# A change to a kernel

A Trainium2 kernel in raw Bass. Each change is traced through the code before it is run; then its result is given, and at the end why.

## The inputs

From the reference program:

~~~python
kernel_name = 'mk_gnn_resnorm_d2_gnn_r8_7613c3'
~~~

The reference program's inputs, by name, type and shape:

~~~text
x: float32 [12500, 32]
src: int32 [212500]
dst: int32 [212500]
edge_attr_32: float32 [212500, 32]
edge_type_86: int32 [212500]
L0_gnn_W1: float32 [96, 64]
L0_gnn_b1: float32 [64]
L0_gnn_W2: float32 [64, 32]
L0_gnn_b2: float32 [32]
L1_gnn_weight: float32 [16, 32, 32]
L1_gnn_w_comp: float32 [86, 16]
L1_gnn_self_loop_weight: float32 [32, 32]
L1_gnn_A1_w: float32 [32, 32]
L1_gnn_A1_b: float32 [32]
L1_gnn_A2_w: float32 [32, 32]
L1_gnn_A2_b: float32 [32]
L1_gnn_rel_emb: float32 [86, 32]
~~~

## The kernel

This version passes the check below. Parts that the changes do not touch are left out, as marked.

~~~python
from contextlib import ExitStack
import numpy as np
import concourse.bass as bass
from concourse import mybir
P = 128
N_NODES, N_EDGES = 12500, 212500
F = 32
HID = 64
BASES = 16
STREAMS = 4
LEN = 512
TILES = LEN // P
SLOTS = STREAMS * TILES
STEPS = -(-N_EDGES // (STREAMS * LEN))
STEPS += -STEPS % 8
STREAM = STEPS * LEN
EDGES = STREAMS * STREAM
ROW = EDGES // P
NODE_COLS = -(-N_NODES // P)
NODES = P * NODE_COLS
CHUNK = 14
CHUNKS = NODE_COLS // CHUNK
GROUPS = [(a, min(a + 4, CHUNK)) for a in range(0, CHUNK, 4)]
SHIFT = 16384
SEARCH = 11
SEARCHES = (NODE_COLS + 1) // SEARCH
HALVES = [(0, 1024), (1024, ROW)]
PARTS = 3
KCH = BASES // 4
BIG = 3.0e38
EPS = 1e-5
PRE = 8
C_BANK = [(2, 3, 6)[n % 3] for n in range(SLOTS - 1)] + [3]
C_FREE = [max(m for m in range(-SLOTS, n) if C_BANK[m % SLOTS] == C_BANK[n]) + 1 for n in range(SLOTS)]
G_BUFS = 8
ZERO = 2 * ROW
N_ZERO = EDGES * F // (P * ZERO)
LATE = 2 * STREAMS * LEN + G_BUFS * LEN + 2 * STREAMS * LEN
LATE = max(LATE, ZERO + 3 * ROW + ROW + 1 + (NODE_COLS + 1) * P // 2)
fp32, bf16, i32 = mybir.dt.float32, mybir.dt.bfloat16, mybir.dt.int32
ALU = mybir.AluOpType
ACT = mybir.ActivationFunctionType
AX = mybir.AxisListType
def bc(ap, shape, axis):
    return ap.unsqueeze(axis).broadcast_to(shape)
class Step:
    def __init__(self, unroll, i, off):
        self.unroll, self.i, self.off = unroll, i, off
        self.known = isinstance(i, int)
        self.at = i * unroll + off
    def plus(self, n):
        return Step(self.unroll, self.i, self.off + n)
    def slot(self, n):
        return self.off % n
    def earlier(self, n):
        return self.i * (self.unroll // n) + self.off // n
    def exists(self):
        return not self.known or 0 <= self.at < STEPS
def run_steps(eng, body, unroll):
    for off in range(unroll):
        body(Step(unroll, 0, off))
    with eng.Fori(1, STEPS // unroll - 1) as i:
        for off in range(unroll):
            body(Step(unroll, i, off))
    for off in range(unroll):
        body(Step(unroll, STEPS // unroll - 1, off))
def build(nc, t):
    ctx = ExitStack()
    with ctx:
        def sb(name, shape, dt=fp32):
            return ctx.enter_context(nc.sbuf_tensor(name, shape, dt))
        def dram(name, shape, dt=fp32):
            return nc.dram_tensor(name, shape, dt, kind="Internal").ap()
        def sem(name):
            return ctx.enter_context(nc.semaphore(name))
        keep_dram = dram("keep_dram", [EDGES], bf16)
        type_dram = dram("type_dram", [EDGES], bf16)
        spread = dram("spread", [EDGES + NODES, F])
        max_rows = dram("max_rows", [EDGES, F])
        sum_rows = dram("sum_rows", [EDGES, 2 * F])
        h_dram = dram("h_dram", [NODES, 4 * F])
        y_dram = dram("y_dram", [NODES, F])
# ... lines 83 to 98 left out
        rel_parts = sb("rel_parts", [P, PARTS, F + BASES], bf16)
        comp_lhs = sb("comp_lhs", [P, 64], bf16)
        row_id = sb("row_id", [P, 1])
        node_half = sb("node_half", [P, NODE_COLS + 1])
        spare_id = sb("spare_id", [P, NODE_COLS])
        eps = sb("eps", [P, 1])
        x = sb("x", [P, NODE_COLS, F])
        early = sb("early", [P, 3 * NODE_COLS * F])
        h = early[:, 0:NODE_COLS * F].rearrange("p (t f) -> p t f", f=F)
        y = early[:, NODE_COLS * F:2 * NODE_COLS * F].rearrange("p (t f) -> p t f", f=F)
        agg = early[:, 2 * NODE_COLS * F:].rearrange("p (t f) -> p t f", f=F)
        dst_i = early[:, 0:ROW].bitcast(i32)
        prev_i = early[:, ROW:2 * ROW].bitcast(i32)
        type_i = early[:, 2 * ROW:3 * ROW].bitcast(i32)
        keep_b = early[:, 3 * ROW:3 * ROW + ROW // 2].bitcast(bf16)
        type_b = early[:, 3 * ROW + ROW // 2:4 * ROW].bitcast(bf16)
        sel_f = early[:, 4 * ROW:4 * ROW + 2 * KCH * P].rearrange("p (k n) -> p k n", n=P)
        head = sb("head", [P, 1], i32)
        step_98 = sb("step_98", [P, P])
        minus_col = sb("minus_col", [P, NODE_COLS + 1])
        head_f = sb("head_f", [P, 1])
        head_col = sb("head_col", [P, NODE_COLS + 1])
        node_less = sb("node_less", [P, NODE_COLS + 1])
        rows_below = sb("rows_below", [P, NODE_COLS + 1])
        inside = sb("inside", [P, 2, NODE_COLS + 1])
        first = sb("first", [P, NODE_COLS + 1])
        last = sb("last", [P, NODE_COLS])
        last_i = sb("last_i", [P, NODE_COLS], i32)
        has = sb("has", [P, NODE_COLS])
        no_edge = sb("no_edge", [P, NODE_COLS])
        place = sb("place", [P, NODE_COLS])
        past = sb("past", [P, NODE_COLS])
        place_i = sb("place_i", [P, NODE_COLS], i32)
        crosses = sb("crosses", [P, STREAMS, NODE_COLS])
        crosses2 = sb("crosses2", [P, STREAMS, NODE_COLS])
        no_cross = sb("no_cross", [P, STREAMS, NODE_COLS])
        border = sb("border", [P, STREAMS, F])
        heads4 = sb("heads4", [STREAMS, 1], i32)
        rows4 = sb("rows4", [STREAMS, F])
        node_a = sb("node_a", [P, CHUNK, F])
        node_b = sb("node_b", [P, CHUNK, F])
# ... lines 140 to 159 left out
        def part(n):
            at[0] += n
            return late[:, at[0] - n:at[0]]
# ... lines 163 to 169 left out
        zero = part(ZERO)
        lift = part(ROW)
        lift_parts = part(ROW + 1).bitcast(bf16).rearrange("p (c n) -> p c n", c=2)
        below = part((NODE_COLS + 1) * P // 2).bitcast(bf16).rearrange("p (t n) -> p t n", n=P)
        counted = part(ROW).bitcast(bf16).rearrange("p (u n) -> p u n", u=2)
        block_i = part(ROW).bitcast(i32)
        comp = sb("comp", [P, 2, 2, LEN], bf16)
        query, score, wmsg = (hid[:, k // 2, k % 2, :] for k in range(3))
        weight = xt
        node_t = hid[:, 1, 1, :]
        psum = ctx.enter_context(nc.psum_tensor("psum", [P, 8, 512], fp32))
        bank = [psum[:, i, :] for i in range(8)]
        loaded = sem("loaded")
        heads_in = sem("heads_in")
        search_in = sem("search_in")
        edges_in = sem("edges_in")
        filled = sem("filled")
        zeroed = sem("zeroed")
        parted = sem("parted")
        prepared = sem("prepared")
        prep_out = sem("prep_out")
        lifted = sem("lifted")
        below_ready = sem("below_ready")
        fetched = [sem(f"fetched{u}") for u in range(2)]
        dve_counted = sem("dve_counted")
        act_counted = sem("act_counted")
        placed = sem("placed")
        x_spread = sem("x_spread")
        ends_in = sem("ends_in")
        ends_out = sem("ends_out")
        dve_done = sem("dve_done")
        act_done = sem("act_done")
        rows_got = [[sem(f"rows_got{n}_{c}") for c in range(CHUNKS)] for n in range(2)]
        border_in = [sem(f"border_in{n}") for n in range(2)]
        centred = sem("centred")
        squared = sem("squared")
        var_ready = sem("var_ready")
        dev_ready = sem("dev_ready")
        node_ready = sem("node_ready")
# ... lines 209 to 239 left out
        rel_done = sem("rel_done")
        key_done = sem("key_done")
        query_ready = sem("query_ready")
        score_ready = sem("score_ready")
        sum_done = sem("sum_done")
        weight_ready = sem("weight_ready")
        coef_done = sem("coef_done")
        prod_ready = sem("prod_ready")
        msg_done = sem("msg_done")
        wmsg_ready = sem("wmsg_ready")
        src_copied = sem("src_copied")
        waits_passed = {nc.sync: sem("sp_passed"), nc.gpsimd: sem("pool_passed")}
        N_CONST = 17
        block = ctx.enter_context(nc.Block())
        def wait_count(eng, s, semaphore, count):
            if s.known and count <= 0:
                return
            eng.wait_ge(semaphore, count)
            if not s.known and eng in waits_passed:
                eng.sem_inc(waits_passed[eng], 1)
        def wait_in(eng, s, semaphores, each=16):
            wait_count(eng, s, semaphores[s.slot(len(semaphores))], (s.earlier(len(semaphores)) + 1) * each)
        def wait_out(eng, s, semaphores, each=16):
            wait_count(eng, s, semaphores[s.slot(len(semaphores))], s.earlier(len(semaphores)) * each)
        def wait_step(eng, s, semaphore, each=1, lag=0, more=0):
            wait_count(eng, s, semaphore, (s.at - lag + 1) * each + more)
        found = [psum[:, 4 * u:4 * u + 4, :].rearrange("p b n -> p (b n)")[:, 0:ROW] for u in range(2)]
        rows_found = [psum[:, 4 * u + 3, 256:256 + NODE_COLS + 1] for u in range(2)]
        spread_v = spread[0:EDGES, :].rearrange("(s p k) f -> s p k f", s=STEPS, p=P)
        spread_heads = spread[0:STREAMS, :]
        max_v = max_rows.rearrange("(s p k) f -> s p k f", s=STEPS, p=P)
        sum_v = sum_rows.rearrange("(s p k) f -> s p k f", s=STEPS, p=P)
# ... lines 272 to 281 left out
        def border_rows(eng, table, n):
            ends = table[EDGES - STREAMS:EDGES, 0:F]
            eng.dma_start(border[:, :, :], ends.partition_broadcast(P)).then_inc(border_in[n], 16)
        @block.sync
        def _(sp):
            def index_load0(s):
                wait_out(sp, s, gathered[0], 16 * SLOTS)
                sp.dma_start(src_idx[:, s.slot(PRE), :], idx_v[s.at]).then_inc(idx_in[0][s.slot(PRE)], 16)
            for off in range(PRE):
                index_load0(Step(PRE, 0, off))
            sp.dma_start(heads4[:, :], t["heads4"]).then_inc(heads_in, 16)
            sp.dma_start(dst_i, t["dst_rows"]).then_inc(search_in, 16)
            sp.dma_start(block_i, t["block_rows"]).then_inc(search_in, 16)
            for tile, name in ((head, "head"), (step_98, "step_98"), (minus_col, "minus_col"),
                               (node_less, "node_less"), (node_half, "node_half")):
                sp.dma_start(tile[:, :], t[name]).then_inc(search_in, 16)
            sp.dma_start(prev_i, t["prev_rows"]).then_inc(edges_in, 16)
            sp.dma_start(type_i, t["type_rows"]).then_inc(edges_in, 16)
            for tile, name in ((spare_id, "spare_id"), (row_id, "row_id"),
                               (ident, "ident"), (w1, "w1"), (w2, "w2"), (b1, "b1"), (a1w, "a1w"),
                               (a1b, "a1b"), (a2w, "a2w"), (self_w, "self_w"), (basis, "basis"),
                               (ones_blk, "ones_blk"), (sel_f, "sel"), (x, "x_nodes")):
                every = tuple(slice(None) for _ in tile.shape)
                sp.dma_start(tile[every], t[name]).then_inc(loaded, 16)
            sp.dma_start(b2[:, :], t["b2"].partition_broadcast(P)).then_inc(loaded, 16)
            sp.dma_start(a2b[:, :], t["a2b"].partition_broadcast(P)).then_inc(loaded, 16)
            sp.dma_start(rel[:, :], t["rel"]).then_inc(loaded, 16)
            sp.wait_ge(prepared, 2)
            sp.dma_start(keep_dram.rearrange("(p n) -> p n", p=P), keep_b).then_inc(prep_out, 16)
            sp.dma_start(type_dram.rearrange("(p n) -> p n", p=P), type_b).then_inc(prep_out, 16)
            sp.wait_ge(prep_out, 32)
            sp.wait_ge(ends_in, 16)
            sp.wait_ge(x_spread, 16 * NODE_COLS)
            sp.dma_start(spread_heads, rows4[:, :]).then_inc(ends_out, 16)
            sp.wait_ge(ends_out, 16)
            def keep_load(n, s):
                wait_step(sp, s, scanned[n], lag=4)
                for g in range(STREAMS):
                    sp.dma_start(keep[F * g:F * g + F, s.slot(4), :],
                                 keep_v[s.at][g].partition_broadcast(F)).then_inc(keep_in[n][s.slot(4)], 16)
            def loads0(s):
                index = s.plus(PRE - 2)
                if index.exists() and (not s.known or index.at >= PRE):
                    index_load0(index)
                wait_step(sp, s, s_turned[0], lag=2)
                sp.dma_start(sp_in[:, s.slot(2)], spread_v[s.at]).then_inc(spread_in[0][s.slot(2)], 16)
                wait_step(sp, s, hid_done, each=2, lag=2)
                sp.dma_start(ea[:, s.slot(2), :], ea_v[s.at]).then_inc(ea_in[s.slot(2)], 16)
                keep_load(0, s)
# ... lines 331 to 334 left out
            for c in range(CHUNKS):
                cols = slice(c * CHUNK, (c + 1) * CHUNK)
                sp.wait_ge(node_ready, c + 1)
                for k in range(4):
                    sp.dma_start(h_nodes[:, cols, k, :], h[:, cols, :]).then_inc(h_out, 16)
                sp.wait_ge(y_ready, c + 1)
                sp.dma_start(y_nodes[:, cols, :], y[:, cols, :]).then_inc(y_out, 16)
            sp.wait_ge(ends_in, 32)
            sp.wait_ge(y_spread, 16 * NODE_COLS)
            sp.dma_start(spread_heads, rows4[:, :]).then_inc(ends_out, 16)
            sp.wait_ge(ends_out, 32)
            def loads1(s):
                wait_out(sp, s, gathered[1], 16 * SLOTS)
                sp.dma_start(src_idx[:, s.slot(2), :], idx_v[s.at]).then_inc(idx_in[1][s.slot(2)], 16)
                wait_step(sp, s, onehot_ready, lag=2)
                sp.dma_start(types[:, s.slot(2)], type_v[s.at].partition_broadcast(P)
                             ).then_inc(types_in[s.slot(2)], 16)
                wait_step(sp, s, s_turned[1], lag=2)
                sp.dma_start(sp_in[:, s.slot(2)], spread_v[s.at]).then_inc(spread_in[1][s.slot(2)], 16)
                keep_load(1, s)
# ... lines 355 to 358 left out
            for c in range(CHUNKS):
                cols = slice(c * CHUNK, (c + 1) * CHUNK)
                sp.wait_ge(node_ready, CHUNKS + c + 1)
                sp.dma_start(out_full[:, cols, :], agg[0:full, cols, :]).then_inc(result_out, 16)
                got = min((c + 1) * CHUNK, tail) - c * CHUNK
                if got > 0:
                    cols = slice(c * CHUNK, c * CHUNK + got)
                    sp.dma_start(out_tail[:, cols, :], agg[full:full + 1, cols, :]).then_inc(result_out, 16)
            sp.wait_ge(result_out, 16 * (CHUNKS + -(-tail // CHUNK)))
        @block.gpsimd
        def _(pool):
            def gather(out, table, index, done):
                pool.indirect_dma_start(out=out, out_offset=None, in_=table,
                                        in_offset=bass.IndirectOffsetOnAxis(ap=index, axis=0)).then_inc(done, 16)
            def scatter(table, index, rows_, done):
                pool.indirect_dma_start(out=table, out_offset=bass.IndirectOffsetOnAxis(ap=index, axis=0),
                                        in_=rows_, in_offset=None).then_inc(done, 16)
            def gathers0(s):
                wait_in(pool, s, idx_in[0])
                wait_step(pool, s, x_turned[0], lag=PRE)
                for k in range(SLOTS):
                    gather(xg0[:, s.slot(PRE), k, :], t["x_dram"], src_idx[:, s.slot(PRE), k:k + 1],
                           gathered[0][s.slot(PRE)])
            for off in range(PRE):
                gathers0(Step(PRE, 0, off))
            pool.wait_ge(heads_in, 16)
            gather(rows4[:, :], t["x_dram"], heads4[:, :], ends_in)
            pool.wait_ge(placed, 1)
            pool.wait_ge(loaded, 16 * N_CONST)
            pool.wait_ge(zeroed, 16 * N_ZERO)
            for k in range(NODE_COLS):
                scatter(spread, place_i[:, k:k + 1], x[:, k, :], x_spread)
            with pool.Fori(1, STEPS // PRE) as i:
                for off in range(PRE):
                    gathers0(Step(PRE, i, off))
            for u in range(2):
                pool.wait_ge(stored[0][u], 16 * (STEPS // 2))
            for c in range(CHUNKS):
                for k in range(c * CHUNK, (c + 1) * CHUNK):
                    gather(agg[:, k, :], max_rows, last_i[:, k:k + 1], rows_got[0][c])
            pool.wait_ge(ends_out, 16)
            for c in range(CHUNKS):
                pool.wait_ge(y_ready, c + 1)
                for k in range(c * CHUNK, (c + 1) * CHUNK):
                    scatter(spread, place_i[:, k:k + 1], y[:, k, :], y_spread)
            pool.wait_ge(y_out, 16 * CHUNKS)
            gather(rows4[:, :], y_dram, heads4[:, :], ends_in)
            pool.wait_ge(h_out, 4 * 16 * CHUNKS)
            def gathers1(s):
                wait_in(pool, s, idx_in[1])
                wait_step(pool, s, x_turned[1], each=STREAMS, lag=2)
                wait_step(pool, s, src_copied, lag=2)
                for k in range(SLOTS):
                    gather(xg[:, s.slot(2), k, :], h_dram, src_idx[:, s.slot(2), k:k + 1],
                           gathered[1][s.slot(2)])
            run_steps(pool, gathers1, 4)
            for u in range(4):
                pool.wait_ge(stored[1][u], 16 * (STEPS // 4))
            for c in range(CHUNKS):
                if c >= 2:
                    pool.wait_ge(added, c - 1)
                    pool.wait_ge(picked, c - 1)
                for k in range(CHUNK):
                    col = c * CHUNK + k
                    gather(last_rows[:, c % 2, k, :], sum_rows, last_i[:, col:col + 1], rows_got[1][c])
        @block.scalar
        def _(act):
            act.wait_ge(filled, 1)
            act.wait_ge(search_in, 112)
            flat = spread[0:EDGES, :].rearrange("e f -> (e f)").rearrange("(k p n) -> k p n", p=P, n=ZERO)
            for k in range(N_ZERO):
                act.dma_start(flat[k], zero).then_inc(zeroed, 16)
            for k in range(1, NODE_COLS + 1, 2):
                for q, (a, b) in enumerate(HALVES):
                    act.wait_ge(fetched[1], 2 * (k // 2) + q + 1)
                    if k > 1:
                        act.wait_ge(act_counted, 2 * (k // 2) + q - 1)
                    act.activation(counted[:, 1, a:b], found[1][:, a:b], ACT.Sign, bias=node_half[:, k:k + 1],
                                   scale=-1.0, accum_out=inside[:, q, k:k + 1]).then_inc(act_counted, 1)
            act.wait_ge(loaded, 16 * N_CONST)
            def store(n, s, tile, view):
                wait_step(act, s, o_ready[n])
                act.dma_start(view[s.at], tile).then_inc(stored[n][s.slot(len(stored[n]))], 16)
            def step0(s):
                u = s.slot(2)
# ... lines 444 to 456 left out
            def layer_norm(n):
                act.wait_ge(centred, n + 1)
                act.activation(node_c[:, :, :], node_b[:, :, :], ACT.Square).then_inc(squared, 1)
                act.wait_ge(var_ready, n + 1)
                act.activation(stat_b[:, :], stat_a[:, :], ACT.Sqrt, bias=eps[:, 0:1],
                               scale=1.0 / F).then_inc(dev_ready, 1)
            def turned_copy(n):
                act.wait_ge(turned, n + 1)
                if n > 0:
                    act.wait_ge(mapped, n)
                whole = P * sum(b - a == 4 for a, b in GROUPS)
                rest_rows = F * (CHUNK % 4)
                act.copy(node_t[:, 0:whole], bank[6][:, 0:whole])
                act.copy(node_t[0:rest_rows, whole:whole + P],
                         bank[6][0:rest_rows, whole:whole + P]).then_inc(turned_sb, 1)
# ... lines 472 to 474 left out
            def comp_copies(s):
                for q in range(2):
                    wait_step(act, s, comp_done)
                    wait_step(act, s, coef_done, each=SLOTS, lag=2)
                    act.copy(comp[:, s.slot(2), q, :], bank[q][:, :]).then_inc(comp_ready, 1)
            def x4_copy(s, g):
                wait_step(act, s, x_turned[1], each=STREAMS, more=g - 3)
                wait_step(act, s, prod_ready, each=SLOTS, lag=2)
                wait_step(act, s, key_done, lag=2)
                act.copy(x4[:, s.slot(2), g, :], bank[g % 2][:, :]).then_inc(x_ready[1], 1)
            def attend(s):
                wait_step(act, s, sum_done)
                wait_step(act, s, wmsg_ready, lag=2)
                act.activation(weight[:, s.slot(2), :], bank[1][:, :], ACT.Tanh, scale=float(F) ** -0.5
                               ).then_inc(weight_ready, 1)
            def src_copy(s):
                wait_in(act, s, gathered[1], 16 * SLOTS)
                wait_out(act, s, stored[1])
                act.copy(out1[:, s.slot(4), :, F:2 * F], xg[:, s.slot(2), :, 0:F]).then_inc(src_copied, 1)
            def finish(s):
                wait_step(act, s, o_turned[1])
                act.copy(out1[:, s.slot(4), :, 0:F], bank[4][:, :].rearrange("p (k f) -> p k f", f=F)
                         ).then_inc(o_ready[1], 1)
                wait_step(act, s, src_copied)
                store(1, s, out1[:, s.slot(4)], sum_v)
            def step1(s):
                ahead, behind = s.plus(1), s.plus(-1)
                attend(s)
                if ahead.exists():
                    comp_copies(ahead)
                    for g in range(STREAMS):
                        x4_copy(ahead, g)
                    src_copy(ahead)
                if behind.exists():
                    finish(behind)
# ... lines 510 to 518 left out
                    act.wait_ge(turned, CHUNKS + c)
                act.copy(y[:, 0:CHUNK, :], last_rows[:, c % 2, :, F:2 * F]).then_inc(picked, 1)
                turned_copy(CHUNKS + c)
                layer_norm(CHUNKS + c)
        @block.vector
        def _(dve):
            done = [0]
            def link(ins):
                done[0] += 1
                ins.then_inc(dve_done, 1)
                dve.wait_ge(dve_done, done[0])
            dve.memset(zero, 0.0).then_inc(filled, 1)
            dve.wait_ge(search_in, 112)
            link(dve.tensor_tensor(lift, dst_i, block_i, ALU.subtract))
            link(dve.tensor_copy(lift_parts[:, 0, 0:ROW], lift))
            dve.tensor_tensor(lift_parts[:, 1, 0:ROW], lift, lift_parts[:, 0, 0:ROW], ALU.subtract
                              ).then_inc(lifted, 1)
            dve.memset(lift_parts[:, 0, ROW:ROW + 1], 1.0).then_inc(lifted, 1)
            link(dve.tensor_copy(head_f[:, :], head[:, :]))
            link(dve.tensor_scalar(head_col[:, :], minus_col[:, :], head_f[:, 0:1], None, ALU.add))
            def count(k):
                for q, (a, b) in enumerate(HALVES):
                    dve.wait_ge(fetched[0], 2 * (k // 2) + q + 1)
                    if k > 0:
                        dve.wait_ge(dve_counted, 2 * (k // 2) + q - 1)
                    dve.tensor_scalar(counted[:, 0, a:b], found[0][:, a:b], node_less[:, k:k + 1], None,
                                      ALU.is_lt, ALU.add, accum_out=inside[:, q, k:k + 1]
                                      ).then_inc(dve_counted, 1)
            next_count = 0
            for c in range(SEARCHES):
                cols = slice(c * SEARCH, (c + 1) * SEARCH)
                dve.tensor_tensor(below[:, cols, :], bc(step_98[:, :], [P, SEARCH, P], 1),
                                  bc(head_col[:, cols], [P, SEARCH, P], 2), ALU.is_gt).then_inc(below_ready, 1)
                if c == 1:
                    dve.wait_ge(edges_in, 32)
                    dve.tensor_tensor(keep_b, dst_i, prev_i, ALU.is_equal).then_inc(prepared, 1)
                    dve.tensor_copy(type_b, type_i).then_inc(prepared, 1)
                while next_count < c * SEARCH:
                    count(next_count)
                    next_count += 2
            while next_count < NODE_COLS + 1:
                count(next_count)
                next_count += 2
            for semaphore in (dve_counted, fetched[0]):
                dve.wait_ge(semaphore, 2 * ((NODE_COLS + 2) // 2))
            for semaphore in (act_counted, fetched[1]):
                dve.wait_ge(semaphore, 2 * ((NODE_COLS + 1) // 2))
            link(dve.tensor_tensor(inside[:, 0, :], inside[:, 0, :], inside[:, 1, :], ALU.add))
            link(dve.tensor_scalar(inside[:, 0, 1::2], inside[:, 0, 1::2], 0.5, 0.5 * ROW, ALU.mult, ALU.add))
            for u in range(2):
                link(dve.tensor_scalar(rows_below[:, u::2], rows_found[u][:, u::2], -1.0, 0.0, ALU.add, ALU.max))
            link(dve.scalar_tensor_tensor(first[:, :], rows_below[:, :], float(ROW), inside[:, 0, :],
                                          ALU.mult, ALU.add))
            dve.memset(eps[:, :], EPS).then_inc(filled, 1)
            dve.memset(comp_lhs[:, :], 0.0).then_inc(filled, 1)
            dve.wait_ge(filled, 3)
            dve.wait_ge(loaded, 16 * N_CONST)
            begin, end = first[:, 0:NODE_COLS], first[:, 1:NODE_COLS + 1]
            link(dve.tensor_tensor(has[:, :], end, begin, ALU.is_gt))
            link(dve.tensor_scalar(last[:, :], end, -1.0, 0.0, ALU.add, ALU.max))
            def table_row(edge, out):
                link(dve.tensor_scalar(out, edge, float(STREAMS), None, ALU.mult))
                for g in range(1, STREAMS):
                    link(dve.tensor_scalar(past[:, :], edge, float(g * STREAM), float(1 - EDGES), ALU.is_ge,
                                           ALU.mult))
                    link(dve.tensor_tensor(out, out, past[:, :], ALU.add))
            table_row(last[:, :], place[:, :])
            link(dve.tensor_copy(last_i[:, :], place[:, :]))
            table_row(begin, place[:, :])
            link(dve.tensor_tensor(place[:, :], place[:, :], spare_id[:, :], ALU.subtract))
            link(dve.tensor_tensor(place[:, :], place[:, :], has[:, :], ALU.mult))
            link(dve.tensor_tensor(place[:, :], place[:, :], spare_id[:, :], ALU.add))
            dve.tensor_copy(place_i[:, :], place[:, :]).then_inc(placed, 1)
            link(dve.tensor_scalar(no_edge[:, :], has[:, :], -1.0, BIG, ALU.add, ALU.mult))
            for g in range(1, STREAMS):
                link(dve.tensor_scalar(crosses2[:, g, :], begin, float(g * STREAM), None, ALU.is_lt))
                link(dve.tensor_scalar(crosses[:, g, :], last[:, :], float(g * STREAM), None, ALU.is_ge))
                link(dve.tensor_tensor(crosses[:, g, :], crosses[:, g, :], crosses2[:, g, :], ALU.mult))
                link(dve.tensor_scalar(no_cross[:, g, :], crosses[:, g, :], -1.0, BIG, ALU.add, ALU.mult))
            dve.wait_ge(loaded, 16 * N_CONST)
            link(dve.tensor_copy(rel_parts[:, 0, :], rel[:, :]))
            link(dve.tensor_tensor(rest[:, :], rel[:, :], rel_parts[:, 0, :], ALU.subtract))
            link(dve.tensor_copy(rel_parts[:, 1, :], rest[:, :]))
            link(dve.tensor_tensor(rest2[:, :], rest[:, :], rel_parts[:, 1, :], ALU.subtract))
            link(dve.tensor_copy(rel_parts[:, 2, :], rest2[:, :]))
            for q in range(PARTS):
                link(dve.tensor_copy(comp_lhs[:, q * BASES:(q + 1) * BASES], rel_parts[:, q, F:F + BASES]))
            dve.tensor_copy(sel[:, :, :], sel_f[:, :, :]).then_inc(parted, 1)
            def before(s, tile, start=0.0):
                u = s.slot(2)
                return start if s.known and s.at == 0 else tile[:, 1 - u, LEN - 1:LEN]
            def spread_scan(n, s, b):
                wait_in(dve, s, keep_in[n], 16 * STREAMS)
                wait_step(dve, s, s_turned[n])
                wait_step(dve, s, d_ready[n], lag=1)
                dve.tensor_tensor_scan(dt_[:, s.slot(2), :], keep[:, s.slot(4), :], bank[b][:, :],
                                       before(s, dt_), ALU.mult, ALU.add).then_inc(d_ready[n], 1)
            def step0(s):
                u = s.slot(2)
                wait_step(dve, s, hid_done, each=2, lag=2)
                spread_scan(0, s, 1)
                wait_step(dve, s, scanned[0], lag=2)
                dve.tensor_scalar(fresh[:, u, :], keep[:, s.slot(4), :], -1.0, BIG, ALU.add, ALU.mult
                                  ).then_inc(fresh_ready, 1)
                wait_step(dve, s, v_done)
# ... lines 624 to 626 left out
                dve.tensor_tensor_scan(scan[:, u, :], fresh[:, u, :], bank[4][:, :], before(s, scan, -BIG),
                                       ALU.add, ALU.max).then_inc(scanned[0], 1)
            run_steps(dve, step0, PRE)
            shape = [P, CHUNK, F]
            def layer_norm(n, out):
                link(dve.tensor_reduce(stat_a[:, :], node_a[:, :, :], AX.X, ALU.add))
                link(dve.tensor_scalar(stat_c[:, :], stat_a[:, :], 1.0 / F, None, ALU.mult))
                dve.tensor_tensor(node_b[:, :, :], node_a[:, :, :], bc(stat_c[:, :], shape, 2), ALU.subtract
                                  ).then_inc(centred, 1)
                dve.wait_ge(centred, n + 1)
                dve.wait_ge(squared, n + 1)
                dve.tensor_reduce(stat_a[:, :], node_c[:, :, :], AX.X, ALU.add).then_inc(var_ready, 1)
                dve.wait_ge(dev_ready, n + 1)
                link(dve.reciprocal(stat_c[:, :], stat_b[:, :]))
                dve.tensor_tensor(out, node_b[:, :, :], bc(stat_c[:, :], shape, 2), ALU.mult
                                  ).then_inc(node_ready, 1)
                dve.wait_ge(node_ready, n + 1)
            dve.wait_ge(border_in[0], 16)
            for c in range(CHUNKS):
                cols = slice(c * CHUNK, (c + 1) * CHUNK)
                dve.wait_ge(rows_got[0][c], 16 * CHUNK)
                v = agg[:, cols, :]
                for g in range(1, STREAMS):
                    link(dve.tensor_tensor(node_b[:, :, :], bc(border[:, g - 1, :], shape, 1),
                                           bc(no_cross[:, g, cols], shape, 2), ALU.add))
                    link(dve.tensor_tensor(v, v, node_b[:, :, :], ALU.max))
                link(dve.tensor_tensor(v, v, bc(b2[:, :], shape, 1), ALU.add))
                link(dve.tensor_tensor(v, v, bc(no_edge[:, cols], shape, 2), ALU.add))
                link(dve.tensor_tensor(v, v, x[:, cols, :], ALU.max))
                link(dve.tensor_tensor(node_a[:, :, :], v, x[:, cols, :], ALU.add))
                layer_norm(c, h[:, cols, :])
                dve.wait_ge(mapped, c + 1)
                dve.tensor_tensor(y[:, cols, :], bank[7][:, 0:CHUNK * F].rearrange("p (t f) -> p t f", f=F),
                                  bc(a2b[:, :], shape, 1), ALU.add).then_inc(y_ready, 1)
            def one_hot(s):
                wait_in(dve, s, types_in)
                wait_step(dve, s, rel_done, lag=2)
                dve.tensor_scalar(onehot[:, s.slot(2), :, :], types[:, s.slot(2), :, :], row_id[:, 0:1], None,
                                  ALU.is_equal).then_inc(onehot_ready, 1)
            def find_query(s):
                wait_step(dve, s, d_ready[1])
                wait_step(dve, s, rel_done)
                wait_step(dve, s, score_ready, lag=1)
                dve.tensor_tensor(query, dt_[:, s.slot(2), :], bank[5][:, :], ALU.add).then_inc(query_ready, 1)
            def find_score(s):
                wait_step(dve, s, query_ready)
                wait_step(dve, s, key_done)
                wait_step(dve, s, sum_done, lag=1)
                dve.scalar_tensor_tensor(score, bank[0][:, :], a1b[:, 0:1], query, ALU.add, ALU.mult
                                         ).then_inc(score_ready, 1)
            def product(s, n):
                k, g = divmod(n, STREAMS)
                wait_step(dve, s, coef_done, each=SLOTS, more=n - SLOTS + 1)
                wait_step(dve, s, x_ready[1], each=STREAMS, more=g - 3)
                wait_step(dve, s, msg_done, each=KCH, more=k - 3 - G_BUFS // STREAMS)
                dve.tensor_tensor(prod[:, n % G_BUFS, :], x4[:, s.slot(2), g, :],
                                  bank[C_BANK[n]][:, :], ALU.mult).then_inc(prod_ready, 1)
            def weigh(s):
                wait_step(dve, s, msg_done, each=KCH)
                wait_step(dve, s, weight_ready)
                wait_step(dve, s, scanned[1], lag=1)
                dve.scalar_tensor_tensor(wmsg, weight[:, s.slot(2), :], 0.0, bank[7][:, :], ALU.max, ALU.mult
                                         ).then_inc(wmsg_ready, 1)
            def sum_scan(s):
                wait_step(dve, s, wmsg_ready)
                wait_step(dve, s, o_turned[1], lag=2)
                dve.tensor_tensor_scan(scan[:, s.slot(2), :], keep[:, s.slot(4), :], wmsg, before(s, scan),
                                       ALU.mult, ALU.add).then_inc(scanned[1], 1)
            def step1(s):
                for n in range(SLOTS):
# ... lines 697 to 719 left out
            for c in range(CHUNKS):
                cols = slice(c * CHUNK, (c + 1) * CHUNK)
                dve.wait_ge(rows_got[1][c], 16 * CHUNK)
                v = agg[:, cols, :]
                nei = last_rows[:, c % 2, :, 0:F]
                for g in range(1, STREAMS):
                    link(dve.tensor_tensor(node_b[:, :, :], bc(border[:, g - 1, :], shape, 1),
                                           bc(crosses[:, g, cols], shape, 2), ALU.mult))
                    link(dve.tensor_tensor(v, nei if g == 1 else v, node_b[:, :, :], ALU.add))
                dve.wait_ge(mapped, CHUNKS + c + 1)
                dve.tensor_tensor(node_a[:, :, :], v, bank[7][:, 0:CHUNK * F].rearrange("p (t f) -> p t f", f=F),
                                  ALU.add).then_inc(added, 1)
                dve.wait_ge(added, c + 1)
                link(dve.tensor_tensor(node_b[:, :, :], node_a[:, :, :], bc(has[:, cols], shape, 2), ALU.mult))
                link(dve.scalar_tensor_tensor(node_a[:, :, :], node_b[:, :, :], 0.0, h[:, cols, :],
                                              ALU.max, ALU.add))
                layer_norm(CHUNKS + c, v)
        @block.tensor
        def _(pe):
            pe.wait_ge(lifted, 2)
            for k in range(NODE_COLS + 1):
                u = k % 2
                if k % SEARCH == 0:
                    pe.wait_ge(below_ready, k // SEARCH + 1)
                for q, half in enumerate(HALVES):
                    if k >= 2:
                        pe.wait_ge((dve_counted, act_counted)[u], 2 * (k // 2) + q - 1)
                    for a in range(*half, 512):
                        b = min(a + 512, ROW)
                        for c in range(2):
                            last_ = pe.matmul(found[u][:, a:b], below[:, k, :], lift_parts[:, c, a:b],
                                              start=c == 0, stop=c == 1)
                    if q == 1:
                        last_ = pe.matmul(rows_found[u][:, k:k + 1], below[:, k, :],
                                          lift_parts[:, 0, ROW:ROW + 1], start=True, stop=True)
                    last_.then_inc(fetched[u], 1)
            pe.wait_ge(loaded, 16 * N_CONST)
            pe.wait_ge(parted, 1)
            def spread_turn(n, s, b):
                wait_in(pe, s, spread_in[n])
                out = bank[b][:, :].rearrange("p (n j) -> p j n", j=TILES)
                for j in range(TILES):
                    last_ = pe.transpose(out[:, j, :], sp_in[:, s.slot(2), j * STREAMS:(j + 1) * STREAMS, :],
                                         ident[:, :])
                last_.then_inc(s_turned[n], 1)
            def scan_turn(n, s, b):
                wait_step(pe, s, scanned[n])
                wait_step(pe, s, o_ready[n], lag=1)
                src = scan[:, s.slot(2), :].rearrange("p (n j) -> p j n", j=TILES)
                for j in range(TILES):
                    last_ = pe.transpose(bank[b][:, P * j:P * j + P], src[:, j, :], ident[:, :])
                last_.then_inc(o_turned[n], 1)
            def step0(s):
# ... lines 773 to 784 left out
                for q in range(2):
                    wait_step(pe, s, relu_done, each=2, lag=1, more=q - 1)
                    for k, rhs in enumerate((xt, ea, dt_)):
                        if rhs is dt_:
                            wait_step(pe, s, d_ready[0])
# ... lines 790 to 799 left out
            def node_map(n, source, weights):
                if n > 0:
                    pe.wait_ge(turned_sb, n)
                for k, (a, b) in enumerate(GROUPS):
                    m = F * (b - a)
                    last_ = pe.transpose(bank[6][0:m, P * k:P * k + P], source[:, a:b, :], ident[:, :])
                last_.then_inc(turned, 1)
                pe.wait_ge(turned_sb, n + 1)
                for k, (a, b) in enumerate(GROUPS):
                    m = F * (b - a)
                    last_ = pe.matmul(bank[7][:, F * a:F * b], node_t[0:m, P * k:P * k + P],
# ... lines 811 to 817 left out
            def coef(s, n):
                k, g = divmod(n, STREAMS)
                wait_step(pe, s, prod_ready, each=SLOTS, lag=1, more=C_FREE[n])
                pe.matmul(bank[C_BANK[n]][:, :], sel[:, (g % 2) * KCH + k, :], comp[:, s.slot(2), g // 2, :],
                          start=True, stop=True).then_inc(coef_done, 1)
            def messages(s, k):
                wait_step(pe, s, prod_ready, each=SLOTS, more=(k + 1) * STREAMS - SLOTS)
                if k == 0:
                    wait_step(pe, s, wmsg_ready, lag=1)
                for g in range(STREAMS):
                    last_ = pe.matmul(bank[7][F * g:F * g + F, :], basis[:, k, :],
                                      prod[:, (k * STREAMS + g) % G_BUFS, :], start=k == 0, stop=k == KCH - 1,
                                      tile_position=(0, F * g))
                last_.then_inc(msg_done, 1)
            def score_sum(s):
                wait_step(pe, s, score_ready)
                pe.matmul(bank[1][:, :], ones_blk[:, :], score, start=True, stop=True).then_inc(sum_done, 1)
            def compose(s):
                wait_step(pe, s, onehot_ready)
                wait_step(pe, s, score_ready, lag=1)
                wait_step(pe, s, weight_ready, lag=1)
                for g in range(STREAMS):
                    o = 64 * (g % 2)
                    last_ = pe.matmul(bank[g // 2][o:o + 64, :], comp_lhs[:, :], onehot[:, s.slot(2), g, :],
                                      start=True, stop=True, tile_position=(0, o))
                last_.then_inc(comp_done, 1)
            def relate(s):
                wait_step(pe, s, onehot_ready)
                wait_step(pe, s, query_ready, lag=1)
                for q in range(PARTS):
                    for g in range(STREAMS):
                        last_ = pe.matmul(bank[5][F * g:F * g + F, :], rel_parts[:, q, 0:F],
                                          onehot[:, s.slot(2), g, :], start=q == 0, stop=q == PARTS - 1,
                                          tile_position=(0, F * g))
                last_.then_inc(rel_done, 1)
            def source_turn(s, g):
                if g == 0:
                    wait_in(pe, s, gathered[1], 16 * SLOTS)
                if g < 2:
                    wait_step(pe, s, comp_ready, each=2, more=g - 1)
                else:
                    wait_step(pe, s, x_ready[1], each=STREAMS, more=g - 2 - 3)
                out = bank[g % 2][:, :].rearrange("p (n j) -> p j n", j=TILES)
                for j in range(TILES):
                    last_ = pe.transpose(out[:, j, :], xg[:, s.slot(2), j * STREAMS + g, :], ident[:, :])
                last_.then_inc(x_turned[1], 1)
            def find_key(s):
                wait_step(pe, s, x_ready[1], each=STREAMS)
                for g in range(STREAMS):
                    last_ = pe.matmul(bank[0][F * g:F * g + F, :], a1w[:, :], x4[:, s.slot(2), g, :],
                                      start=True, stop=True, tile_position=(0, F * g))
                last_.then_inc(key_done, 1)
# ... lines 870 to 908 left out
def _blocks(a, n):
    r, c = a.shape
    out = np.zeros((n * r, n * c), a.dtype)
    for i in range(n):
        out[i * r:(i + 1) * r, i * c:(i + 1) * c] = a
    return out
def kernel(x, src, dst, edge_attr_32, edge_type_86, L0_gnn_W1, L0_gnn_b1, L0_gnn_W2, L0_gnn_b2,
# ... lines 916 to 946 left out
    arrays = {
# ... lines 948 to 955 left out
        "step_98": np.tile(nodes[:, 0], (P, 1)),
        "minus_col": np.tile(-np.arange(NODE_COLS + 1, dtype=f32), (P, 1)),
# ... lines 958 to 961 left out
        "b1": np.tile(np.asarray(L0_gnn_b1), 2).reshape(P, 1),
        "b2": np.asarray(L0_gnn_b2),
        "a1w": np.concatenate([np.asarray(L1_gnn_A1_w).T, np.zeros((P - F, F), f32)]),
        "a1b": np.tile(np.asarray(L1_gnn_A1_b), 4).reshape(P, 1),
# ... lines 966 to 980 left out
    t = {k: nc.dram_tensor("in_" + k, a.shape, mybir.dt.from_np(a.dtype), kind="ExternalInput").ap()
         for k, a in arrays.items()}
    t["out"] = nc.dram_tensor("out", (N_NODES, F), fp32, kind="ExternalOutput").ap()
# ... lines 984 to 987 left out
~~~

## The check

Each version is built for the chip and then run in the instruction-level simulator with its race detector on. The run must end, and the outputs must be finite and agree with the reference within bounds. A version can fail by a data race, a semaphore race, a deadlock, NaN or inf, wrong values, a read of memory that it has not written, or a refusal by the build. The simulator fills memory that was never written with NaN and refuses most reads of bytes that still belong to an earlier tile.

## Change 1, to the kernel above

~~~diff
--- before.py
+++ after.py
@@ -24,6 +24,7 @@
 SHIFT = 16384
 SEARCH = 11
 SEARCHES = (NODE_COLS + 1) // SEARCH
+EARLY_COLS = 5 * SEARCH - 1
 HALVES = [(0, 1024), (1024, ROW)]
 PARTS = 3
 KCH = BASES // 4
@@ -193,6 +194,7 @@
         fetched = [sem(f"fetched{u}") for u in range(2)]
         dve_counted = sem("dve_counted")
         act_counted = sem("act_counted")
+        rows_read = sem("rows_read")
         placed = sem("placed")
         x_spread = sem("x_spread")
         ends_in = sem("ends_in")
@@ -249,7 +251,8 @@
         wmsg_ready = sem("wmsg_ready")
         src_copied = sem("src_copied")
         waits_passed = {nc.sync: sem("sp_passed"), nc.gpsimd: sem("pool_passed")}
-        N_CONST = 17
+        N_CONST = 16
+        N_SEARCH = 8
         block = ctx.enter_context(nc.Block())
         def wait_count(eng, s, semaphore, count):
             if s.known and count <= 0:
@@ -293,11 +296,12 @@
             sp.dma_start(dst_i, t["dst_rows"]).then_inc(search_in, 16)
             sp.dma_start(block_i, t["block_rows"]).then_inc(search_in, 16)
             for tile, name in ((head, "head"), (step_98, "step_98"), (minus_col, "minus_col"),
-                               (node_less, "node_less"), (node_half, "node_half")):
+                               (node_less, "node_less"), (node_half, "node_half"),
+                               (spare_id, "spare_id")):
                 sp.dma_start(tile[:, :], t[name]).then_inc(search_in, 16)
             sp.dma_start(prev_i, t["prev_rows"]).then_inc(edges_in, 16)
             sp.dma_start(type_i, t["type_rows"]).then_inc(edges_in, 16)
-            for tile, name in ((spare_id, "spare_id"), (row_id, "row_id"),
+            for tile, name in ((row_id, "row_id"),
                                (ident, "ident"), (w1, "w1"), (w2, "w2"), (b1, "b1"), (a1w, "a1w"),
                                (a1b, "a1b"), (a2w, "a2w"), (self_w, "self_w"), (basis, "basis"),
                                (ones_blk, "ones_blk"), (sel_f, "sel"), (x, "x_nodes")):
@@ -311,9 +315,9 @@
             sp.dma_start(type_dram.rearrange("(p n) -> p n", p=P), type_b).then_inc(prep_out, 16)
             sp.wait_ge(prep_out, 32)
             sp.wait_ge(ends_in, 16)
+            sp.wait_ge(zeroed, 16 * N_ZERO)
+            sp.dma_start(spread_heads, rows4[:, :]).then_inc(ends_out, 16)
             sp.wait_ge(x_spread, 16 * NODE_COLS)
-            sp.dma_start(spread_heads, rows4[:, :]).then_inc(ends_out, 16)
-            sp.wait_ge(ends_out, 16)
             def keep_load(n, s):
                 wait_step(sp, s, scanned[n], lag=4)
                 for g in range(STREAMS):
@@ -383,10 +387,12 @@
                 gathers0(Step(PRE, 0, off))
             pool.wait_ge(heads_in, 16)
             gather(rows4[:, :], t["x_dram"], heads4[:, :], ends_in)
-            pool.wait_ge(placed, 1)
             pool.wait_ge(loaded, 16 * N_CONST)
             pool.wait_ge(zeroed, 16 * N_ZERO)
+            pool.wait_ge(ends_out, 16)
             for k in range(NODE_COLS):
+                if k in (0, EARLY_COLS):
+                    pool.wait_ge(placed, 1 + (k > 0))
                 scatter(spread, place_i[:, k:k + 1], x[:, k, :], x_spread)
             with pool.Fori(1, STEPS // PRE) as i:
                 for off in range(PRE):
@@ -396,7 +402,6 @@
             for c in range(CHUNKS):
                 for k in range(c * CHUNK, (c + 1) * CHUNK):
                     gather(agg[:, k, :], max_rows, last_i[:, k:k + 1], rows_got[0][c])
-            pool.wait_ge(ends_out, 16)
             for c in range(CHUNKS):
                 pool.wait_ge(y_ready, c + 1)
                 for k in range(c * CHUNK, (c + 1) * CHUNK):
@@ -424,7 +429,7 @@
         @block.scalar
         def _(act):
             act.wait_ge(filled, 1)
-            act.wait_ge(search_in, 112)
+            act.wait_ge(search_in, 16 * N_SEARCH)
             flat = spread[0:EDGES, :].rearrange("e f -> (e f)").rearrange("(k p n) -> k p n", p=P, n=ZERO)
             for k in range(N_ZERO):
                 act.dma_start(flat[k], zero).then_inc(zeroed, 16)
@@ -528,7 +533,9 @@
                 ins.then_inc(dve_done, 1)
                 dve.wait_ge(dve_done, done[0])
             dve.memset(zero, 0.0).then_inc(filled, 1)
-            dve.wait_ge(search_in, 112)
+            link(dve.memset(eps[:, :], EPS))
+            link(dve.memset(comp_lhs[:, :], 0.0))
+            dve.wait_ge(search_in, 16 * N_SEARCH)
             link(dve.tensor_tensor(lift, dst_i, block_i, ALU.subtract))
             link(dve.tensor_copy(lift_parts[:, 0, 0:ROW], lift))
             dve.tensor_tensor(lift_parts[:, 1, 0:ROW], lift, lift_parts[:, 0, 0:ROW], ALU.subtract
@@ -544,6 +551,36 @@
                     dve.tensor_scalar(counted[:, 0, a:b], found[0][:, a:b], node_less[:, k:k + 1], None,
                                       ALU.is_lt, ALU.add, accum_out=inside[:, q, k:k + 1]
                                       ).then_inc(dve_counted, 1)
+            def table_row(edge, out, a, b):
+                link(dve.tensor_scalar(out, edge, float(STREAMS), None, ALU.mult))
+                for g in range(1, STREAMS):
+                    link(dve.tensor_scalar(past[:, a:b], edge, float(g * STREAM), float(1 - EDGES), ALU.is_ge,
+                                           ALU.mult))
+                    link(dve.tensor_tensor(out, out, past[:, a:b], ALU.add))
+            def place_nodes(a, b):
+                lo = a + 1 if a > 0 else 0
+                for semaphore in (dve_counted, fetched[0]):
+                    dve.wait_ge(semaphore, 2 * ((b + 2) // 2))
+                for semaphore in (act_counted, fetched[1]):
+                    dve.wait_ge(semaphore, 2 * ((b + 1) // 2))
+                even, odd = (slice(lo + (u - lo) % 2, b + 1, 2) for u in range(2))
+                new = slice(lo, b + 1)
+                for u, cols in enumerate((even, odd)):
+                    dve.tensor_scalar(rows_below[:, cols], rows_found[u][:, cols], -1.0, 0.0, ALU.add,
+                                      ALU.max).then_inc(rows_read, 1)
+                link(dve.tensor_tensor(inside[:, 0, new], inside[:, 0, new], inside[:, 1, new], ALU.add))
+                link(dve.tensor_scalar(inside[:, 0, odd], inside[:, 0, odd], 0.5, 0.5 * ROW, ALU.mult, ALU.add))
+                dve.wait_ge(rows_read, 2 if a == 0 else 4)
+                link(dve.scalar_tensor_tensor(first[:, new], rows_below[:, new], float(ROW), inside[:, 0, new],
+                                              ALU.mult, ALU.add))
+                begin, end = first[:, a:b], first[:, a + 1:b + 1]
+                row, spare = place[:, a:b], spare_id[:, a:b]
+                link(dve.tensor_tensor(has[:, a:b], end, begin, ALU.is_gt))
+                table_row(begin, row, a, b)
+                link(dve.tensor_tensor(row, row, spare, ALU.subtract))
+                link(dve.tensor_tensor(row, row, has[:, a:b], ALU.mult))
+                link(dve.tensor_tensor(row, row, spare, ALU.add))
+                dve.tensor_copy(place_i[:, a:b], row).then_inc(placed, 1)
             next_count = 0
             for c in range(SEARCHES):
                 cols = slice(c * SEARCH, (c + 1) * SEARCH)
@@ -556,39 +593,17 @@
                 while next_count < c * SEARCH:
                     count(next_count)
                     next_count += 2
+                if c * SEARCH == EARLY_COLS + 1:
+                    place_nodes(0, EARLY_COLS)
             while next_count < NODE_COLS + 1:
                 count(next_count)
                 next_count += 2
-            for semaphore in (dve_counted, fetched[0]):
-                dve.wait_ge(semaphore, 2 * ((NODE_COLS + 2) // 2))
-            for semaphore in (act_counted, fetched[1]):
-                dve.wait_ge(semaphore, 2 * ((NODE_COLS + 1) // 2))
-            link(dve.tensor_tensor(inside[:, 0, :], inside[:, 0, :], inside[:, 1, :], ALU.add))
-            link(dve.tensor_scalar(inside[:, 0, 1::2], inside[:, 0, 1::2], 0.5, 0.5 * ROW, ALU.mult, ALU.add))
-            for u in range(2):
-                link(dve.tensor_scalar(rows_below[:, u::2], rows_found[u][:, u::2], -1.0, 0.0, ALU.add, ALU.max))
-            link(dve.scalar_tensor_tensor(first[:, :], rows_below[:, :], float(ROW), inside[:, 0, :],
-                                          ALU.mult, ALU.add))
-            dve.memset(eps[:, :], EPS).then_inc(filled, 1)
-            dve.memset(comp_lhs[:, :], 0.0).then_inc(filled, 1)
-            dve.wait_ge(filled, 3)
-            dve.wait_ge(loaded, 16 * N_CONST)
+            place_nodes(EARLY_COLS, NODE_COLS)
+            dve.wait_ge(placed, 2)
             begin, end = first[:, 0:NODE_COLS], first[:, 1:NODE_COLS + 1]
-            link(dve.tensor_tensor(has[:, :], end, begin, ALU.is_gt))
             link(dve.tensor_scalar(last[:, :], end, -1.0, 0.0, ALU.add, ALU.max))
-            def table_row(edge, out):
-                link(dve.tensor_scalar(out, edge, float(STREAMS), None, ALU.mult))
-                for g in range(1, STREAMS):
-                    link(dve.tensor_scalar(past[:, :], edge, float(g * STREAM), float(1 - EDGES), ALU.is_ge,
-                                           ALU.mult))
-                    link(dve.tensor_tensor(out, out, past[:, :], ALU.add))
-            table_row(last[:, :], place[:, :])
+            table_row(last[:, :], place[:, :], 0, NODE_COLS)
             link(dve.tensor_copy(last_i[:, :], place[:, :]))
-            table_row(begin, place[:, :])
-            link(dve.tensor_tensor(place[:, :], place[:, :], spare_id[:, :], ALU.subtract))
-            link(dve.tensor_tensor(place[:, :], place[:, :], has[:, :], ALU.mult))
-            link(dve.tensor_tensor(place[:, :], place[:, :], spare_id[:, :], ALU.add))
-            dve.tensor_copy(place_i[:, :], place[:, :]).then_inc(placed, 1)
             link(dve.tensor_scalar(no_edge[:, :], has[:, :], -1.0, BIG, ALU.add, ALU.mult))
             for g in range(1, STREAMS):
                 link(dve.tensor_scalar(crosses2[:, g, :], begin, float(g * STREAM), None, ALU.is_lt))
@@ -739,6 +754,8 @@
             pe.wait_ge(lifted, 2)
             for k in range(NODE_COLS + 1):
                 u = k % 2
+                if k == EARLY_COLS + 1:
+                    pe.wait_ge(rows_read, 2)
                 if k % SEARCH == 0:
                     pe.wait_ge(below_ready, k // SEARCH + 1)
                 for q, half in enumerate(HALVES):
~~~

### Trace

1. Hunks in order.
   - Constants: adds `EARLY_COLS = 5 * SEARCH - 1`, which is 54.
   - Semaphores: adds `rows_read`.
   - Counts: `N_CONST` 17 to 16, and `N_SEARCH = 8`.
   - SP loads: `spare_id` moves from `loaded` to `search_in`.
   - SP heads: the `spread_heads` write moves ahead of the `x_spread` wait and now waits `zeroed`; the SP `ends_out` 16 wait goes.
   - Pool: waits `ends_out` 16 before the x scatters, waits `placed` 1 at k = 0 and 2 at k = 54; its later `ends_out` wait goes.
   - ACT: `search_in` wait becomes 128.
   - DVE top: memsets of `eps` and `comp_lhs` move here, linked.
   - DVE: adds `table_row` with column bounds and `place_nodes`; the latter is called at c = 5 and after the last count. It touches `rows_below`, `inside`, `first`, `has`, `place`, `past`, `spare_id`, `place_i` and PSUM `rows_found`. The old tail goes.
   - PE: waits `rows_read` 2 at k = 55.

2. Sizes. STEPS = 104, EDGES = 212992, STREAM = 53248, ROW = 1664, NODE_COLS = 98, SEARCHES = 9. The search runs k = 0..98, 99 boundaries.

3. DMA counts. `search_in` gets dst, block, head, step_98, minus_col, node_less, node_half, spare_id: 8 × 16 = 128, matching both waits. `loaded` gets 13 in the loop (row_id, ident, w1, w2, b1, a1w, a1b, a2w, self_w, basis, ones_blk, sel_f, x) plus b2, a2b, rel: 16, matching `N_CONST`. The DVE lost one `loaded` wait. `spare_id`, read in `place_nodes`, is covered by `search_in`; another `dve.wait_ge(loaded, 16 * N_CONST)` still stands before `rel_parts`.

4. First call, `place_nodes(0, 54)`, at c = 5 since 5 × 11 = 55. The preceding while loop has issued counts 0, 2, ..., 54. Waits: `dve_counted` and `fetched[0]` at 2 × (56 // 2) = 56, and even k from 0 to 54 are 28, two increments each: 56. `act_counted` and `fetched[1]` at 2 × (55 // 2) = 54, and odd k from 1 to 53 are 27: 54. All columns 0..54 are therefore found and counted.

5. Can the PE write bank 3 or bank 7 while the DVE reads `rows_found`? `rows_found[u]` lies in bank 4u+3, columns 256..354, and `found[u]` uses columns 0..127 of that same bank, so any later matmul of the search would be a bank conflict under the Trainium skill's PSUM page. The PE stops at `if k == EARLY_COLS + 1: pe.wait_ge(rows_read, 2)` before any matmul of k = 55. Both DVE reads carry `.then_inc(rows_read, 1)`, so 2 means both ended. ACT's last read of bank 7 was k = 53, covered by `act_counted` 54; its next needs k = 55. No overlap.

6. Does that wait close a cycle? The DVE's first call needs only k ≤ 54, for which the PE needs `below_ready` 5 (c = 0..4). `below_ready` 6, needed at k = 55, is issued in c = 5 before `place_nodes`. ACT for odd k ≤ 53 needs `fetched[1]` and its own counts. Nothing in the first call waits on k = 55, so the chain ends.

7. Slices. a = 0: lo = 0, even 0:55:2 (28 columns), odd 1:55:2 (27). a = 54: lo = 55, even starts at 55 + (−55 % 2) = 56, odd at 55; both run to 99, 22 columns each, together 55..98. No column is treated twice, which matters because the `inside` add is in place. Second call waits: 2 × (100 // 2) = 100 for 50 even k; 2 × (99 // 2) = 98 for 49 odd k. `begin, end` are first[54:98] and first[55:99]; column 54 came from the first call.

8. Same-engine hazards on the DVE. The `rows_below` writes are not linked, yet `dve.wait_ge(rows_read, 2 if a == 0 else 4)` stands before `first` is formed. After PE release, ACT may write `inside[:, q, 55]` while the DVE still works on `inside[:, 0, 0:55]`: different columns. The last copy to `place_i` is unlinked. The next user of `place` columns 0:54 is `table_row(last...)`, after `dve.wait_ge(placed, 2)`; the second call touches 54:98 only. `past` is sliced alike. `has` is complete before `no_edge` by links.

9. Semaphore ambiguity. `rows_read` and `placed` each have one incrementing engine, in order; counts 3 and 4 of `rows_read` come after k = 98, long past the PE's wait.

10. Scatters. Pool k = 0..53 read `place_i` columns the first call wrote; k = 54 waits `placed` 2. The DVE meanwhile writes columns 54:98, other bytes.

11. Heads before scatters: do values survive? Row of an edge is 4·edge − g·(EDGES − 1) = 4·(edge − g·STREAM) + g, so row g belongs only to edge g·STREAM. A node scattered there begins at that edge, and the head row by its name and use holds x of the node owning that edge, so both writes carry the same data; if the node began earlier, no scatter reaches row g. Empty nodes go to spare rows. The order of the two writes therefore does not alter the result. The filling of `heads4` is left out; the passing order used it as that node's row.

12. Ordering on `spread`. Zeroes, then SP `wait_ge(zeroed, ...)`, heads, `ends_out` 16, Pool's wait, scatters, `x_spread`, SP loads. The loads follow the heads through the Pool chain although SP no longer waits `ends_out` itself. `rows4` is gathered again by Pool only later, after its `ends_out` wait, so the heads DMA has finished reading. The second heads write takes `ends_out` to 32, after `y_spread`, so 16 and 32 stay unambiguous.

13. Deadlock across queues. SP waits `prepared` 2 (DVE c = 1, before any count), `prep_out`, `ends_in` (Pool, after its first gathers, whose indices SP issued first), `zeroed` (ACT's first work). Pool then waits `loaded`, issued by SP earlier, and `ends_out`. `placed` does not depend on Pool. No loop.

14. Removed `filled` 3: `eps` and `comp_lhs` are now written at the top, ahead of `parted` and `var_ready`, through which PE and ACT reach them. Whether an unseen line waits `filled` above 1 cannot be told from step0 or the other omitted parts; every printed wait is 1. One extra semaphore and no new SBUF.

15. Forecast. No fault was found. The riskiest new access is the mid-search read of `rows_found` in banks 3 and 7, closed by `pe.wait_ge(rows_read, 2)` at k = 55 with `act_counted` 54. Second is the reordered heads write, closed by the row formula and `pool.wait_ge(ends_out, 16)`. A pass is expected.

Verdict before the run: it passes the check (chance of passing: 88 in 100).

### Result

The version passed the check.

## Why change 1 passed

A near version failed with a data race:

~~~text
PsumBankConflict: PSUM bank conflict (core 0): DVE READ(psum) and the earlier PE WRITE(psum) both use PSUM bank 3, partitions 0-31, and nothing orders them: the earlier instruction is PE instruction #513 and engine DVE is only synchronized with PE instructions through #495.
Prior Instruction I-8183 :  PE Matmult out=[dt.float32@psum_set+1848:[[4096, 128], [1, 1]]] in=[dt.bfloat16@late_set+11648:[[32642, 128], [1, 1]], dt.bfloat16@late_set+20482:[[32642, 128], [1, 128]]] start_tensor_calc=True stop_tensor_calc=True tile_size=(128, 128) tile_position=(0, 0)  update:S[fetched0]++1
[cut]
~~~

From that version to this one:

~~~diff
--- before.py
+++ after.py
@@ -195,4 +195,5 @@
         dve_counted = sem("dve_counted")
         act_counted = sem("act_counted")
+        rows_read = sem("rows_read")
         placed = sem("placed")
         x_spread = sem("x_spread")
@@ -565,9 +566,10 @@
                 even, odd = (slice(lo + (u - lo) % 2, b + 1, 2) for u in range(2))
                 new = slice(lo, b + 1)
+                for u, cols in enumerate((even, odd)):
+                    dve.tensor_scalar(rows_below[:, cols], rows_found[u][:, cols], -1.0, 0.0, ALU.add,
+                                      ALU.max).then_inc(rows_read, 1)
                 link(dve.tensor_tensor(inside[:, 0, new], inside[:, 0, new], inside[:, 1, new], ALU.add))
                 link(dve.tensor_scalar(inside[:, 0, odd], inside[:, 0, odd], 0.5, 0.5 * ROW, ALU.mult, ALU.add))
-                for u, cols in enumerate((even, odd)):
-                    link(dve.tensor_scalar(rows_below[:, cols], rows_found[u][:, cols], -1.0, 0.0, ALU.add,
-                                           ALU.max))
+                dve.wait_ge(rows_read, 2 if a == 0 else 4)
                 link(dve.scalar_tensor_tensor(first[:, new], rows_below[:, new], float(ROW), inside[:, 0, new],
                                               ALU.mult, ALU.add))
@@ -753,4 +755,6 @@
             for k in range(NODE_COLS + 1):
                 u = k % 2
+                if k == EARLY_COLS + 1:
+                    pe.wait_ge(rows_read, 2)
                 if k % SEARCH == 0:
                     pe.wait_ge(below_ready, k // SEARCH + 1)
~~~

The riskiest point is the first `place_nodes` call. It reads `rows_found[u]`, in banks 3 and 7, while the search still has k = 55..98 to write, and each k's last matmuls land in bank 4u+3.

What keeps it right is `pe.wait_ge(rows_read, 2)` at `k == EARLY_COLS + 1`, met only by the two `tensor_scalar` reads, which now carry `.then_inc(rows_read, 1)`.

The near version has neither. There the PE's gate for k = 56 was `dve_counted` 55 and 56, and `count(54)` already brings it to 56, so the PE could run on.

The message fits. Each k issues 9 matmuls, so #495 ends k = 54 and #513 ends k = 56. Offset 1848 = 3·512 + 256 + 56, which is column 56 of `rows_found[0]`. The message does not print the DVE instruction. The other DVE read of bank 3 at that point, in `count(54)`, is ordered before #513 by `dve_counted` 56, which leaves the `rows_below` read for u = 0.

The rule is the Trainium skill's PSUM page: two engines may not access one bank × quadrant at once, even at different columns. The message applies it to bank 3, partitions 0-31. In the passing kernel before the change these reads came after every `fetched` wait, with no search matmul left.

On a chip. No chip run of this version is shown, and a pass in the simulator leaves that open.

The trace in hindsight. The forecast was right. Step 5 decided it, with step 6 showing the new PE wait closes no cycle.

Step 5 has one false phrase: "any later matmul of the search would be a bank conflict". Of the 9 matmuls per k, only 3 write bank 4u+3 (two for columns 1536..1663, one for `rows_found`); the other 6 write other banks.

Step 11 rests partly on a guess, since the filling of `heads4` is left out, and step 14 on unseen `filled` waits. The pass settles both for the simulator: the reordered heads write gave accepted values, and the run ended.

To carry over. When a read of PSUM results is moved into a loop whose matmuls still write the same bank, check that the writing engine waits for that read, since disjoint columns and the existing count semaphores do not order it.
